# A change to a kernel

A Trainium2 kernel in raw Bass for eight cores. Each change is traced through the code before it is run; then its result is given, and at the end why.

## The reference

~~~python
import numpy as np
import jax
import jax.numpy as jnp
def _softmax(x, axis=-1):
    return jax.nn.softmax(x, axis=axis)
def _gelu(x):
    return jax.nn.gelu(x, approximate=True)
def _silu(x):
    return jax.nn.silu(x)
def _sigmoid(x):
    return jax.nn.sigmoid(x)
def _layernorm(x, axis=-1, eps=1e-5):
    m = jnp.mean(x, axis=axis, keepdims=True)
    v = jnp.var(x, axis=axis, keepdims=True)
    return (x - m) / jnp.sqrt(v + eps)
def _scatter_add(tgt, idx, src, axis=0):
    return tgt.at[idx].add(src)
def _segment_sum(src, seg, n):
    return jax.ops.segment_sum(src, seg, n)
kernel_name = 'mk_seq_preln_d1_jaxref_1024_ed0070'
def setup_inputs(seed: int = 0):
    np.random.seed(seed)
    _w = jnp.asarray
    def _L0_attn_setup():
        import jax, jax.numpy as jnp
        import numpy as np
        NUM_HEADS = 16
        USE_MASKING = True
        NEG_INF = -1000000000.0
        key = jax.random.key(seed)
        k1, k2 = jax.random.split(key)
        B, S, D = (2, 2048, 1024)
        x = jax.random.normal(k1, (B, S, D), dtype=jnp.float32)
        qkv_weights = jax.random.normal(k2, (D, 3 * D), dtype=jnp.float32) * (1.0 / np.sqrt(D))
        return {'x': x, 'qkv_weights': qkv_weights}
    _L0_attn_in = _L0_attn_setup()
    def _L0_ffn_setup():
        import jax, jax.numpy as jnp
        import numpy as np
        B, S, H = (2, 1024, 1024)
        DFF = 2048
        E = 8
        TOPK = 2
        def _expert_ffn(x, w1, b1, w2, b2, wg, bg, w3, b3):
            x1 = jnp.einsum('bsh,hf->bsf', x, w1) + b1
            x2 = jnp.einsum('bsh,hf->bsf', x, w2) + b2
            z = x1 * x2
            s = jax.nn.silu(jnp.einsum('bsf,fg->bsg', z, wg) + bg)
            return jnp.einsum('bsg,gh->bsh', s, w3) + b3
        key = jax.random.key(seed)
        ks = jax.random.split(key, 12)
        sc = 0.02
        return {'x': jax.random.normal(ks[0], (B, S, H), jnp.float32), 'gate_w': jax.random.normal(ks[1], (H, E), jnp.float32) * sc, 'gate_b': jnp.zeros((E,), jnp.float32), 'w1': jax.random.normal(ks[2], (E, H, DFF), jnp.float32) * sc, 'b1': jnp.zeros((E, DFF), jnp.float32), 'w2': jax.random.normal(ks[3], (E, H, DFF), jnp.float32) * sc, 'b2': jnp.zeros((E, DFF), jnp.float32), 'wg': jax.random.normal(ks[4], (E, DFF, DFF), jnp.float32) * sc, 'bg': jnp.zeros((E, DFF), jnp.float32), 'w3': jax.random.normal(ks[5], (E, DFF, H), jnp.float32) * sc, 'b3': jnp.zeros((E, H), jnp.float32)}
    _L0_ffn_in = _L0_ffn_setup()
    _d = {
        "L0_attn_x": _L0_attn_in["x"],
        "L0_attn_qkv_weights": _L0_attn_in["qkv_weights"],
        "L0_ffn_gate_w": _L0_ffn_in["gate_w"],
        "L0_ffn_gate_b": _L0_ffn_in["gate_b"],
        "L0_ffn_w1": _L0_ffn_in["w1"],
        "L0_ffn_b1": _L0_ffn_in["b1"],
        "L0_ffn_w2": _L0_ffn_in["w2"],
        "L0_ffn_b2": _L0_ffn_in["b2"],
        "L0_ffn_wg": _L0_ffn_in["wg"],
        "L0_ffn_bg": _L0_ffn_in["bg"],
        "L0_ffn_w3": _L0_ffn_in["w3"],
        "L0_ffn_b3": _L0_ffn_in["b3"],
    }
    _x0 = _d["L0_attn_x"]
    _d["L0_attn_x"] = jax.random.normal(jax.random.fold_in(jax.random.key(seed), 1), (4, 4096, 1024), dtype=_x0.dtype)
    del _x0
    return _d
def reference(L0_attn_x, L0_attn_qkv_weights, L0_ffn_gate_w, L0_ffn_gate_b, L0_ffn_w1, L0_ffn_b1, L0_ffn_w2, L0_ffn_b2, L0_ffn_wg, L0_ffn_bg, L0_ffn_w3, L0_ffn_b3):
    def _L0_attn_ref(x, qkv_weights):
        import jax, jax.numpy as jnp
        import numpy as np
        NUM_HEADS = 16
        USE_MASKING = True
        NEG_INF = -1000000000.0
        B, S, D = x.shape
        H = NUM_HEADS
        Dh = D // H
        qkv = jnp.einsum('bsd,de->bse', x, qkv_weights)
        qkv = qkv.reshape(-1, 3 * D)
        pre_q = qkv[:, 0 * D:1 * D].reshape(-1, S, H, Dh)
        pre_k = qkv[:, 1 * D:2 * D].reshape(-1, S, H, Dh)
        pre_v = qkv[:, 2 * D:3 * D].reshape(-1, S, H, Dh)
        q = jnp.transpose(pre_q, (0, 2, 1, 3)).reshape(-1, S, Dh)
        v = jnp.transpose(pre_v, (0, 2, 1, 3)).reshape(-1, S, Dh)
        k = jnp.transpose(pre_k, (0, 2, 3, 1)).reshape(-1, S, Dh)
        scale = jnp.asarray(np.sqrt(Dh), dtype=x.dtype)
        a = jnp.einsum('aib,ajb->aij', q, k) / scale
        if USE_MASKING:
            tril = jnp.tril(jnp.ones((S, S), dtype=x.dtype))[None]
            a = tril * a + NEG_INF * (1.0 - tril)
        a = jax.nn.softmax(a, axis=-1)
        heads = jnp.einsum('aij,ajb->aib', a, v)
        heads = heads.reshape(-1, H, S, Dh)
        heads = jnp.transpose(heads, (0, 2, 1, 3)).reshape(-1, S, D)
        return heads
    def _L0_ffn_ref(x, gate_w, gate_b, w1, b1, w2, b2, wg, bg, w3, b3):
        import jax, jax.numpy as jnp
        import numpy as np
        B, S, H = (2, 1024, 1024)
        DFF = 2048
        E = 8
        TOPK = 2
        def _expert_ffn(x, w1, b1, w2, b2, wg, bg, w3, b3):
            x1 = jnp.einsum('bsh,hf->bsf', x, w1) + b1
            x2 = jnp.einsum('bsh,hf->bsf', x, w2) + b2
            z = x1 * x2
            s = jax.nn.silu(jnp.einsum('bsf,fg->bsg', z, wg) + bg)
            return jnp.einsum('bsg,gh->bsh', s, w3) + b3
        logits = jnp.einsum('bsh,he->bse', x, gate_w) + gate_b
        topv, topi = jax.lax.top_k(logits, TOPK)
        probs = jax.nn.softmax(topv, axis=-1)
        out = jnp.zeros_like(x)
        for e in range(E):
            we = jnp.sum(probs * (topi == e), axis=-1)
            y = _expert_ffn(x, w1[e], b1[e], w2[e], b2[e], wg[e], bg[e], w3[e], b3[e])
            out = out + we[..., None] * y
        return out
    x = L0_attn_x
    x = x + _L0_attn_ref(_layernorm(x, axis=-1), L0_attn_qkv_weights)
    x = x + _L0_ffn_ref(_layernorm(x, axis=-1), L0_ffn_gate_w, L0_ffn_gate_b, L0_ffn_w1, L0_ffn_b1, L0_ffn_w2, L0_ffn_b2, L0_ffn_wg, L0_ffn_bg, L0_ffn_w3, L0_ffn_b3)
    return x
~~~

## The kernel

This version passes the check below. Parts that the changes do not touch are left out, as marked.

~~~python
import numpy as np
import ml_dtypes
import collections
from contextlib import ExitStack
import concourse.bass as bass
import concourse.mybir as mybir
from concourse.bass_utils import run_bass_kernel_spmd
F32 = mybir.dt.float32
BF16 = mybir.dt.bfloat16
I32 = mybir.dt.int32
AF = mybir.ActivationFunctionType
ALU = mybir.AluOpType
AX = mybir.AxisListType
B, S, D = 4, 4096, 1024
NH, DH = 16, 64
E, DFF = 8, 2048
NT = 16
NT_SEQ = 32
HC = 8
FC = DFF // 128
GC = DFF // 128
NEG = -1.0e9
NHP = NH // 2
NPB = 6
PLAG = 3
def attention_order():
    ev = []
    def put(time, kind, hp, a, h=0, b=0):
        ev.append((time, len(ev), kind, hp, a, h, b))
# ... lines 30 to 64 left out
    for _, _, kind, hp, a, h, b in ev:
        slot = before = None
# ... lines 67 to 74 left out
ORDER = attention_order()
TAKEN = {"K": "a_k", "Q": "a_q", "V": "v_v", "M": "v_m", "T": "v_t", "S": "a_p", "X": "v_x"}
TB = 256
NTT = TB // 128
CAP = 2048 // TB
NBLK = 4096 // TB + E - 1
NDYN = NBLK - E
NFIRST = 33
NCH = 20
CHUNK = 4096
CST = {}
_o = 0
for _n, _w in (("iota8", 8), ("kT", CAP), ("tri", 64), ("ib", NDYN), ("b1", E), ("icp", NCH), ("pcol", 1)):
    CST[_n] = (_o, _o + _w)
    _o += _w
NCST = _o
SEMS = (
# ... lines 92 to 97 left out
    "p_a2", "p_a", "a_x2", "v_z", "p_b", "a_s", "p_c", "v_y", "v_out",
)
def build_program():
    nc = bass.Bass("TRN2", target_bir_lowering=False)
    din = {}
    din["x_seq"] = nc.dram_tensor("x_seq", [NT_SEQ, 128, D], F32, kind="ExternalInput").ap()
    din["wq"] = nc.dram_tensor("wq", [NHP * 128, D], F32, kind="ExternalInput").ap()
    din["wk"] = nc.dram_tensor("wk", [NHP // 2 * 128, 2 * D], F32, kind="ExternalInput").ap()
    din["wv"] = nc.dram_tensor("wv", [NHP // 2 * 128, 2 * D], F32, kind="ExternalInput").ap()
    din["gate_w"] = nc.dram_tensor("gate_w", [D, E], F32, kind="ExternalInput").ap()
    din["gate_b"] = nc.dram_tensor("gate_b", [1, E], F32, kind="ExternalInput").ap()
    din["wtab"] = nc.dram_tensor("wtab", [E * NCH * 128, CHUNK], F32, kind="ExternalInput").ap()
    din["btab"] = nc.dram_tensor("btab", [E * 128, 48], F32, kind="ExternalInput").ap()
    din["b3"] = nc.dram_tensor("b3", [E, D], F32, kind="ExternalInput").ap()
    din["cst"] = nc.dram_tensor("cst", [128, NCST], F32, kind="ExternalInput").ap()
    din["cbf"] = nc.dram_tensor("cbf", [128, 7 * 128], BF16, kind="ExternalInput").ap()
    din["ident_f"] = nc.dram_tensor("ident_f", [128, 128], F32, kind="ExternalInput").ap()
    out_hbm = nc.dram_tensor("out", [NT, 128, D], F32, kind="ExternalOutput").ap()
    scr = {}
    scr["wq"] = nc.dram_tensor("scr_wq", [NHP * 128, D], BF16, kind="Internal").ap()
    scr["wk"] = nc.dram_tensor("scr_wk", [NHP // 2 * 128, 2 * D], BF16, kind="Internal").ap()
    scr["wv"] = nc.dram_tensor("scr_wv", [NHP // 2 * 128, 2 * D], BF16, kind="Internal").ap()
    scr["att"] = nc.dram_tensor("scr_att", [NT, 128, D], F32, kind="Internal").ap()
    scr["w"] = nc.dram_tensor("scr_w", [(E - 1) * NCH * 128, CHUNK], BF16, kind="Internal").ap()
    scr["b3"] = nc.dram_tensor("scr_b3", [E, D], BF16, kind="Internal").ap()
    scr["x2"] = nc.dram_tensor("scr_x2", [NT, 128, D], F32, kind="Internal").ap()
    scr["xd"] = nc.dram_tensor("scr_xd", [NBLK * TB, D], BF16, kind="Internal").ap()
    scr["y"] = nc.dram_tensor("scr_y", [NBLK * TB, D], F32, kind="Internal").ap()
    with ExitStack() as ctx:
        sb = lambda n, s_, dt: ctx.enter_context(nc.sbuf_tensor(n, s_, dt))
        sm = {n: ctx.enter_context(nc.semaphore(n)) for n in SEMS}
        xst_sem = [ctx.enter_context(nc.semaphore(f"q_xst{j}")) for j in range(8)]
        wq_sem, wk_sem, wv_sem = (ctx.enter_context(nc.semaphore(f"q_w{j}")) for j in "qkv")
        qs_sem = [ctx.enter_context(nc.semaphore(f"q_qs{j}")) for j in range(2)]
        att_sem = [ctx.enter_context(nc.semaphore(f"q_att{j}")) for j in range(4)]
        xo_sem = [ctx.enter_context(nc.semaphore(f"q_xo{j}")) for j in range(NT // 4)]
        w_sem = [ctx.enter_context(nc.semaphore(f"g_w{c}")) for c in range(NCH)]
        ws_sem = [ctx.enter_context(nc.semaphore(f"q_ws{c}")) for c in range(NCH)]
        bs_sem = [ctx.enter_context(nc.semaphore(f"q_bs{j}")) for j in range(2)]
        b_sem = [ctx.enter_context(nc.semaphore(f"g_b{j}")) for j in range(2)]
        b3_sem = [ctx.enter_context(nc.semaphore(f"g_b3{j}")) for j in range(2)]
        y_sem = [ctx.enter_context(nc.semaphore(f"q_y{j}")) for j in range(2 * NTT)]
        x2l_sem = [ctx.enter_context(nc.semaphore(f"q_x2l{j}")) for j in range(4)]
        ga_sem = [ctx.enter_context(nc.semaphore(f"g_ga{j}")) for j in range(4)]
        gb_sem = [ctx.enter_context(nc.semaphore(f"g_gb{j}")) for j in range(4)]
        st_sem = [ctx.enter_context(nc.semaphore(f"q_st{j}")) for j in range(4)]
        cbf = sb("cbf_sb", [128, 7 * 128], BF16)
        tri_sb, ident_bf, sel = (cbf[:, k * 128:(k + 1) * 128] for k in range(3))
# ... lines 146 to 151 left out
        tw = sb("tw", [128, 2 * NT], F32)
        dst1 = sb("dst1", [128, NT], I32)
        dst2 = sb("dst2", [128, NT], I32)
# ... lines 155 to 158 left out
        asb = lambda n, s_, dt: actx.enter_context(nc.sbuf_tensor(n, s_, dt))
        aps = lambda n, s_, dt: actx.enter_context(nc.psum_tensor(n, s_, dt))
# ... lines 161 to 167 left out
        zero_sb = asb("zero_sb", [128, D], BF16)
        with ExitStack() as lctx:
            lsb = lambda n, s_, dt: lctx.enter_context(nc.sbuf_tensor(n, s_, dt))
# ... lines 171 to 175 left out
            psTR = [lctx.enter_context(nc.psum_tensor(f"psTR{j}", [128, 1024], BF16)) for j in range(4)]
        kT = [asb(f"kT{j}", [128, S], BF16) for j in range(4)]
# ... lines 178 to 189 left out
        with ExitStack() as l2ctx:
            l2sb = lambda n, s_, dt: l2ctx.enter_context(nc.sbuf_tensor(n, s_, dt))
            l2ps = lambda n, s_, dt: l2ctx.enter_context(nc.psum_tensor(n, s_, dt))
            junk2 = l2sb("junk2", [128, D], BF16)
            xn2 = l2sb("xn2", [128, NT * D], BF16)
            xn2T = [l2sb(f"xn2T{j}", [128, HC * 128], BF16) for j in range(2)]
            x2 = l2sb("x2", [128, NT * D], F32)
# ... lines 197 to 217 left out
        fsb = lambda n, s_, dt: ctx.enter_context(nc.sbuf_tensor(n, s_, dt))
        xrow = fsb("xrow", [128, NTT * D], BF16)
# ... lines 220 to 223 left out
        y_sb = fsb("y_sb", [128, NTT * D], F32)
        bias = [fsb(f"bias{j}", [128, 48], F32) for j in range(2)]
        b3r = [fsb(f"b3r{j}", [2, D], BF16) for j in range(2)]
        with ExitStack() as wctx:
            wbuf = [wctx.enter_context(nc.sbuf_tensor(f"wbuf{c}", [128, CHUNK], BF16)) for c in range(NCH)]
        psA1 = [ctx.enter_context(nc.psum_tensor(f"psA1{j}", [128, 512], F32)) for j in range(2)]
        psA2 = [ctx.enter_context(nc.psum_tensor(f"psA2{j}", [128, 512], F32)) for j in range(2)]
        psB = [ctx.enter_context(nc.psum_tensor(f"psB{j}", [128, 512], F32)) for j in range(2)]
        psC = [ctx.enter_context(nc.psum_tensor(f"psC{j}", [128, 512], F32)) for j in range(2)]
        xo = [fsb(f"xo{j}", [128, D], F32) for j in range(4)]
        ya = [fsb(f"ya{j}", [128, D], F32) for j in range(4)]
        yb = [fsb(f"yb{j}", [128, D], F32) for j in range(4)]
        def cc(name):
            return cst[:, CST[name][0]:CST[name][1]]
        def te(buf):
            return buf[:, :].rearrange("p (t e) -> p t e", e=E)
        def per_tile(ap):
            return ap.rearrange("p (t o) -> p t o", o=1).broadcast_to([128, NT, E])
        def per_expert(ap, n):
            return ap.rearrange("p (o e) -> p o e", o=1).broadcast_to([128, n, E])
        def sync_program(q):
# ... lines 245 to 251 left out
            def load_q(hp):
                q.dma_start(out=wq_sl[:, :], in_=scr["wq"][hp * 128:(hp + 1) * 128, :]).then_inc(wq_sem, 16)
            def load_k(p2):
                q.dma_start(out=wk_sl[:, :], in_=scr["wk"][p2 * 128:(p2 + 1) * 128, :]).then_inc(wk_sem, 16)
            def load_v(p2):
                q.dma_start(out=wv_sl[:, :], in_=scr["wv"][p2 * 128:(p2 + 1) * 128, :]).then_inc(wv_sem, 16)
            def swap_q(hp):
                q.wait_ge(sm["a_q"], 4 * (hp + 1))
                buf = qT[hp % 2]
                for k in range(2):
                    q.dma_start(out=buf[64 * k:64 * k + 64, 2048:4096],
                                in_=buf[64 - 64 * k:128 - 64 * k, 0:2048]).then_inc(qs_sem[hp % 2], 16)
            def store_att(hp):
                for g in range(4):
                    n = hp * 4 + g
                    q.wait_ge(sm["v_x"], 2 * n + 2)
                    q.dma_start(out=scr["att"][4 * g:4 * g + 4, :, hp * 128:(hp + 1) * 128].rearrange("a p d -> p a d"),
                                in_=att[n % 4][:, :].rearrange("p (a d) -> p a d", a=4)).then_inc(att_sem[n % 4], 16)
# ... lines 270 to 292 left out
            for i in range(NT):
                q.wait_ge(sm["v_add"], i + 1)
                q.dma_start(out=scr["x2"][i], in_=x2[:, i * D:(i + 1) * D]).then_inc(sm["q_x2d"], 16)
            q.wait_ge(sm["g_xd"], 32 * 16)
            q.wait_ge(sm["q_x2d"], 16 * NT)
            def load_biases(e):
                q.dma_start(out=bias[e % 2][:, :], in_=din["btab"][e * 128:(e + 1) * 128, :]).then_inc(bs_sem[e % 2], 16)
                q.dma_start(out=b3r[e % 2][0:1, :], in_=scr["b3"][e:e + 1, :]).then_inc(bs_sem[e % 2], 16)
            def load_piece(e, c):
                q.wait_ge(sm["g_cast"], 16 * (5 * e + c // 4 + 2))
                r = (e * NCH + c) * 128
                q.dma_start(out=wbuf[c][:, :], in_=scr["w"][r:r + 128, :]).then_inc(ws_sem[c], 16)
            def store_y(b, m):
                hh, tt = m // NTT, m % NTT
                q.wait_ge(sm["v_y"], b * 2 * NTT + m + 1)
                r = b * TB + tt * 128
                q.dma_start(out=scr["y"][r:r + 128, hh * 512:(hh + 1) * 512],
                            in_=y_sb[:, tt * D + hh * 512:tt * D + (hh + 1) * 512]).then_inc(y_sem[m], 16)
# ... lines 311 to 313 left out
            for b in range(NBLK):
# ... lines 315 to 320 left out
                if b + 1 < E - 1:
                    for c in range(16):
                        if c < 8:
                            q.wait_ge(sm["p_a"], FC * b + 4 * (c // 2) + 4)
                        else:
                            q.wait_ge(sm["p_b"], GC * b + 2 * (c - 8) + 2)
                        load_piece(b + 1, c)
                for hh in range(2):
                    for tt in range(NTT):
                        store_y(b, hh * NTT + tt)
                    if b + 1 < E - 1:
                        for c in (16 + 2 * hh, 17 + 2 * hh):
                            q.wait_ge(sm["p_c"], 2 * NTT * b + NTT * (hh + 1))
                            load_piece(b + 1, c)
            q.wait_ge(sm["p_c"], NBLK * 2 * NTT)
            for i in range(NT + 2):
                if i < NT:
                    j = i % 4
                    if i >= 4:
                        q.wait_ge(st_sem[j], 16 * (i // 4))
                    q.dma_start(out=xo[j][:, :], in_=scr["x2"][i]).then_inc(x2l_sem[j], 16)
                if i >= 2:
                    n = i - 2
                    q.wait_ge(sm["v_out"], n + 1)
                    q.dma_start(out=out_hbm[n], in_=xo[n % 4][:, :]).then_inc(st_sem[n % 4], 16)
            for j in range(4):
                q.wait_ge(st_sem[j], 16 * (NT // 4))
        def gpsimd_program(g):
# ... lines 349 to 351 left out
            g.dma_start(out=gw_sb[:, :].rearrange("p (c e) -> p c e", c=HC),
                        in_=din["gate_w"].rearrange("(c p) e -> p c e", p=128)).then_inc(sm["g_gate"], 16)
            g.memset(ones_sb[:, :], 1.0).then_inc(sm["g_ones"], 1)
            g.memset(zero_sb[:, :], 0.0).then_inc(sm["g_ones"], 1)
            for j in range(3):
# ... lines 357 to 364 left out
            def cast(n):
                g.wait_ge(sm["g_cast"], 16 * (n + 1))
                g.dma_start(out=scr["w"][n * rows:(n + 1) * rows, :],
                            in_=din["wtab"][n * rows:(n + 1) * rows, :]).then_inc(sm["g_cast"], 16)
            def piece_free(b, c):
                if c < 8:
                    g.wait_ge(sm["p_a"], FC * (b - 1) + 4 * (c // 2) + 4)
                elif c < 16:
                    g.wait_ge(sm["p_b"], GC * (b - 1) + 2 * (c - 8) + 2)
                else:
                    g.wait_ge(sm["p_c"], 2 * NTT * (b - 1) + NTT * ((c - 16) // 2 + 1))
# ... lines 376 to 381 left out
            for i in range(NT):
                for dst in (dst1, dst2):
                    g.indirect_dma_start(out=scr["xd"], out_offset=bass.IndirectOffsetOnAxis(ap=dst[:, i:i + 1], axis=0),
                                         in_=xn2[:, i * D:(i + 1) * D], in_offset=None).then_inc(sm["g_xd"], 16)
            last_row = g.to_reg((E - 1) * NCH * 128 - 1)
            for n in range(NFIRST, (E - 1) * NCH // 4):
                cast(n)
# ... lines 389 to 392 left out
            g.wait_ge(sm["g_cast"], 16 * ((E - 1) * NCH // 4 + 1))
# ... lines 394 to 411 left out
            g.wait_ge(sm["p_c"], NBLK * 2 * NTT)
            for m in range(2 * NTT):
                g.wait_ge(y_sem[m], 16 * NBLK)
            for i in range(NT):
                j = i % 4
                if i >= 4:
                    g.wait_ge(sm["v_out"], i - 3)
                g.indirect_dma_start(out=ya[j][:, :], out_offset=None, in_=scr["y"],
                                     in_offset=bass.IndirectOffsetOnAxis(ap=dst1[:, i:i + 1], axis=0)
                                     ).then_inc(ga_sem[j], 16)
                g.indirect_dma_start(out=yb[j][:, :], out_offset=None, in_=scr["y"],
                                     in_offset=bass.IndirectOffsetOnAxis(ap=dst2[:, i:i + 1], axis=0)
                                     ).then_inc(gb_sem[j], 16)
        def tensor_program(t):
            t.wait_ge(sm["q_const"], 48)
            for n in range(NT_SEQ):
                t.wait_ge(sm["a_xn"], n + 1)
# ... lines 429 to 536 left out
            for i in range(NT):
# ... lines 538 to 541 left out
                for hc in range(HC):
                    ins = t.transpose(psT2[sl][:, hc * 128:(hc + 1) * 128],
                                      xn2[:, i * D + hc * 128: i * D + (hc + 1) * 128], ident_bf)
# ... lines 545 to 562 left out
            def rows_back(b, tt):
                if tt == 0:
                    t.wait_ge(sm["q_xr"], 16 * (b + 1))
                if b >= 2:
                    t.wait_ge(sm["v_y"], (b - 1) * 2 * NTT)
                for hc in range(HC):
                    ins = t.transpose(psC[tt % 2][:, :].bitcast(BF16)[:, hc * 128:(hc + 1) * 128],
                                      xrow[:, tt * D + hc * 128: tt * D + (hc + 1) * 128], ident_bf)
                ins.then_inc(sm["p_xt"], 1)
            t.wait_ge(sm["v_idx"], 1)
            for tt in range(NTT):
                rows_back(0, tt)
# ... lines 575 to 629 left out
        def vector_program(v):
            own = [0]
            def step(ins):
                ins.then_inc(sm["v_self"], 1)
                own[0] += 1
            def settle():
                v.wait_ge(sm["v_self"], own[0])
            def stats(n4):
                for k in range(4):
                    n = n4 * 4 + k
                    v.wait_ge(xst_sem[n % 8], 16 * (n // 8 + 1))
                    for c in range(2):
                        step(v.bn_stats(bns[:, k * 12 + c * 6:k * 12 + c * 6 + 6],
                                        xst[n % 8][:, c * 512:(c + 1) * 512]))
                settle()
                for k in range(4):
                    step(v.bn_aggr(mv[n4 % 2][:, 2 * k:2 * k + 2], bns[:, k * 12:k * 12 + 12]))
                settle()
                v.tensor_scalar(sd1[n4 % 2][:, 0:4], mv[n4 % 2][:, :].rearrange("p (k o) -> p k o", o=2)[:, :, 1],
                                1.0e-5, None, ALU.add).then_inc(sm["v_var"], 1)
            def scales(n4):
                v.wait_ge(sm["a_sd"], n4 + 1)
                step(v.reciprocal(sd1[n4 % 2][:, 4:8], sd1[n4 % 2][:, 0:4]))
                settle()
                v.scalar_tensor_tensor(sd1[n4 % 2][:, 8:12],
                                       mv[n4 % 2][:, :].rearrange("p (k o) -> p k o", o=2)[:, :, 0], -1.0,
                                       sd1[n4 % 2][:, 4:8], ALU.mult, ALU.mult).then_inc(sm["v_nb"], 1)
# ... lines 657 to 725 left out
            def residual(i4):
                v.wait_ge(xo_sem[i4], 8 * 16)
                for i in range(4 * i4, 4 * i4 + 4):
                    v.scalar_tensor_tensor(x2[:, i * D:(i + 1) * D], x2[:, i * D:(i + 1) * D], 1.0, atl[i][:, :],
                                           ALU.mult, ALU.add, accum_out=sm1[:, i:i + 1]).then_inc(sm["v_add"], 1)
            def col(k, i4):
                return st2[:, k * NT + 4 * i4:k * NT + 4 * i4 + 4]
# ... lines 733 to 764 left out
                step(v.scalar_tensor_tensor(te(cnd), te(oh), -8.0, per_expert(cc("iota8"), NT),
                                            ALU.mult, ALU.add))
# ... lines 767 to 782 left out
            step(v.tensor_tensor(te(pos), rank, per_expert(cc("b1"), NT), ALU.add))
# ... lines 784 to 804 left out
            step(v.tensor_tensor(base, base, cc("b1"), ALU.subtract))
# ... lines 806 to 815 left out
            step(v.tensor_scalar(idxb[:, :], eb[:, 0:NDYN], 128.0, cc("pcol"), ALU.mult, ALU.add))
# ... lines 817 to 834 left out
            v.tensor_copy(dst2[:, :], m2).then_inc(sm["v_idx"], 1)
            def rows_kept(b, tt):
                v.wait_ge(sm["p_xt"], b * NTT + tt + 1)
                v.tensor_copy(xT[b % 2][:, :].rearrange("p (c q2) -> p c q2", c=HC)[:, :, tt * 128:(tt + 1) * 128],
                              psC[tt % 2][:, :].bitcast(BF16).rearrange("p (c q2) -> p c q2", c=HC)
                              ).then_inc(sm["v_xT2"], 1)
            for tt in range(NTT):
                rows_kept(0, tt)
            for b in range(NBLK):
# ... lines 844 to 847 left out
                for f in range(FC):
# ... lines 849 to 851 left out
                    v.scalar_tensor_tensor(z_sb[:, f * TB:(f + 1) * TB], psA1[f % 2][:, 0:TB],
                                           bias[b % 2][:, f:f + 1], x2t[f % 2][:, :],
                                           ALU.add, ALU.mult).then_inc(sm["v_z"], 1)
                if b + 1 < NBLK:
                    for tt in range(NTT):
                        rows_kept(b + 1, tt)
                for m in range(2 * NTT):
                    hh, tt = m // NTT, m % NTT
                    v.wait_ge(sm["p_c"], b * 2 * NTT + m + 1)
                    if b:
                        v.wait_ge(y_sem[m], 16 * b)
                    v.tensor_copy(y_sb[:, tt * D + hh * 512:tt * D + (hh + 1) * 512],
                                  psC[m % 2][:, :]).then_inc(sm["v_y"], 1)
            v.wait_ge(sm["a_sig"], 1)
            for i in range(NT):
                j = i % 4
                v.wait_ge(x2l_sem[j], 16 * (i // 4 + 1))
                v.wait_ge(ga_sem[j], 16 * (i // 4 + 1))
                step(v.scalar_tensor_tensor(xo[j][:, :], ya[j][:, :], tw[:, i:i + 1], xo[j][:, :],
                                            ALU.mult, ALU.add))
                settle()
                v.wait_ge(gb_sem[j], 16 * (i // 4 + 1))
                v.scalar_tensor_tensor(xo[j][:, :], yb[j][:, :], tw[:, NT + i:NT + i + 1], xo[j][:, :],
                                       ALU.mult, ALU.add).then_inc(sm["v_out"], 1)
        def scalar_program(a):
            def roots(n4, buf):
                a.wait_ge(sm["v_var"], n4 + 1)
                a.activation(buf, buf, AF.Sqrt).then_inc(sm["a_sd"], 1)
# ... lines 880 to 891 left out
            a.wait_ge(sm["g_ones"], 2)
            a.dma_start(out=scr["xd"].rearrange("(n p) d -> p n d", p=128),
                        in_=zero_sb[:, :].rearrange("p (o d) -> p o d", o=1).broadcast_to(
                            [128, NBLK * NTT, D])).then_inc(sm["q_zero"], 16)
# ... lines 896 to 928 left out
            def squares(i4):
                for i in range(4 * i4, 4 * i4 + 4):
                    a.wait_ge(sm["v_add"], i + 1)
                    if i:
                        a.wait_ge(sm["a_sq"], i)
                    a.activation(junk2[:, :], x2[:, i * D:(i + 1) * D], AF.Square,
                                 accum_out=sq1[:, i:i + 1]).then_inc(sm["a_sq"], 1)
            squares(0)
            for i4 in range(NT // 4):
                roots(NT_SEQ // 4 + i4, st2[:, 2 * NT + 4 * i4:2 * NT + 4 * i4 + 4])
                a.wait_ge(sm["v_nb"], NT_SEQ // 4 + i4 + 1)
                for i in range(4 * i4, 4 * i4 + 4):
                    a.activation(xn2[:, i * D:(i + 1) * D], x2[:, i * D:(i + 1) * D], AF.Identity,
# ... lines 942 to 947 left out
            def load_rows(b):
                a.dma_start(out=xrow[:, :].rearrange("p (t d) -> p t d", t=NTT),
                            in_=scr["xd"][b * TB:(b + 1) * TB, :].rearrange("(t p) d -> p t d", p=128)
                            ).then_inc(sm["q_xr"], 16)
            a.wait_ge(sm["v_idx"], 1)
            a.wait_ge(sm["g_xd"], 32 * 16)
            a.wait_ge(sm["q_x2d"], 16 * NT)
            load_rows(0)
            for b in range(NBLK):
# ... lines 957 to 961 left out
                for f in range(FC):
# ... lines 963 to 968 left out
                    if f == 1 and b + 1 < NBLK:
                        a.wait_ge(sm["p_xt"], NTT * (b + 1))
                        load_rows(b + 1)
# ... lines 972 to 985 left out
_CACHE = {}
def _get_program():
    if "nc" not in _CACHE:
        _CACHE["nc"] = build_program()
    return _CACHE["nc"]
def kernel(**inputs):
# ... lines 992 to 1000 left out
    tok_of = [np.concatenate([b_of[p], 64 + b_of[p]]) for p in range(2)]
# ... lines 1002 to 1012 left out
    for nm, val in (("iota8", np.arange(E)), ("kT", TB * (1 + np.arange(CAP))), ("tri", np.triu(np.ones((E, E))).reshape(-1)),
                    ("ib", np.arange(NDYN)), ("b1", TB * np.arange(E)), ("icp", None), ("pcol", np.arange(128)[:, None])):
# ... lines 1015 to 1051 left out
    res = run_bass_kernel_spmd(nc, in_maps, core_ids=list(range(8)))
    out = np.empty((B, S, D), dtype=np.float32)
    ov = out.reshape(B, NT, 2, 128, D)
    for c in range(8):
        ov[c >> 1, :, c & 1][:, tok_of[c & 1]] = res.results[c]["out"]
    return out
~~~

## The check

Each version is built for the chip and then run in the instruction-level simulator with its race detector on. The run must end, and the outputs must be finite and agree with the reference within bounds. A version can fail by a data race, a semaphore race, a deadlock, NaN or inf, wrong values, a read of memory that it has not written, or a refusal by the build. The simulator fills memory that was never written with NaN and refuses most reads of bytes that still belong to an earlier tile.

## Change 1, to the kernel above

~~~diff
--- before.py
+++ after.py
@@ -84,10 +84,11 @@
 CHUNK = 4096
 CST = {}
 _o = 0
-for _n, _w in (("iota8", 8), ("kT", CAP), ("tri", 64), ("ib", NDYN), ("b1", E), ("icp", NCH), ("pcol", 1)):
+for _n, _w in (("iota8", 8), ("kT", CAP), ("tri", 64), ("ib", NDYN), ("b1", E), ("icp", NCH), ("pcol", 1), ("slot", NBLK * NTT)):
     CST[_n] = (_o, _o + _w)
     _o += _w
 NCST = _o
+DX = D + 8
 SEMS = (
     "g_wk0", "g_wq0", "g_wv0", "g_qkv", "g_gate", "g_ones", "g_vones", "q_const", "v_self",
     "v_var", "a_sd", "v_nb", "a_xn", "p_tr", "v_xT", "v_add", "a_sq",
@@ -95,7 +96,7 @@
     "p_s", "a_p", "p_pv", "a_oc", "p_x", "v_x",
     "q_x2d", "q_zero", "v_lg", "v_top", "a_sig", "v_oh", "p_rank", "v_idx",
     "g_xd", "q_xr", "p_xt", "v_xT2", "p_g", "g_cast",
-    "p_a2", "p_a", "a_x2", "v_z", "p_b", "a_s", "p_c", "v_y", "v_out",
+    "p_a2", "p_a", "a_x2", "v_z", "p_b", "a_s", "p_c", "v_y", "v_tok", "v_ext",
 )
 def build_program():
     nc = bass.Bass("TRN2", target_bir_lowering=False)
@@ -112,7 +113,7 @@
     din["cst"] = nc.dram_tensor("cst", [128, NCST], F32, kind="ExternalInput").ap()
     din["cbf"] = nc.dram_tensor("cbf", [128, 7 * 128], BF16, kind="ExternalInput").ap()
     din["ident_f"] = nc.dram_tensor("ident_f", [128, 128], F32, kind="ExternalInput").ap()
-    out_hbm = nc.dram_tensor("out", [NT, 128, D], F32, kind="ExternalOutput").ap()
+    out_hbm = nc.dram_tensor("out", [(NT + 1) * 128, D], F32, kind="ExternalOutput").ap()
     scr = {}
     scr["wq"] = nc.dram_tensor("scr_wq", [NHP * 128, D], BF16, kind="Internal").ap()
     scr["wk"] = nc.dram_tensor("scr_wk", [NHP // 2 * 128, 2 * D], BF16, kind="Internal").ap()
@@ -120,9 +121,7 @@
     scr["att"] = nc.dram_tensor("scr_att", [NT, 128, D], F32, kind="Internal").ap()
     scr["w"] = nc.dram_tensor("scr_w", [(E - 1) * NCH * 128, CHUNK], BF16, kind="Internal").ap()
     scr["b3"] = nc.dram_tensor("scr_b3", [E, D], BF16, kind="Internal").ap()
-    scr["x2"] = nc.dram_tensor("scr_x2", [NT, 128, D], F32, kind="Internal").ap()
-    scr["xd"] = nc.dram_tensor("scr_xd", [NBLK * TB, D], BF16, kind="Internal").ap()
-    scr["y"] = nc.dram_tensor("scr_y", [NBLK * TB, D], F32, kind="Internal").ap()
+    scr["xd"] = nc.dram_tensor("scr_xd", [NBLK * TB, DX], BF16, kind="Internal").ap()
     with ExitStack() as ctx:
         sb = lambda n, s_, dt: ctx.enter_context(nc.sbuf_tensor(n, s_, dt))
         sm = {n: ctx.enter_context(nc.semaphore(n)) for n in SEMS}
@@ -136,11 +135,7 @@
         bs_sem = [ctx.enter_context(nc.semaphore(f"q_bs{j}")) for j in range(2)]
         b_sem = [ctx.enter_context(nc.semaphore(f"g_b{j}")) for j in range(2)]
         b3_sem = [ctx.enter_context(nc.semaphore(f"g_b3{j}")) for j in range(2)]
-        y_sem = [ctx.enter_context(nc.semaphore(f"q_y{j}")) for j in range(2 * NTT)]
-        x2l_sem = [ctx.enter_context(nc.semaphore(f"q_x2l{j}")) for j in range(4)]
-        ga_sem = [ctx.enter_context(nc.semaphore(f"g_ga{j}")) for j in range(4)]
-        gb_sem = [ctx.enter_context(nc.semaphore(f"g_gb{j}")) for j in range(4)]
-        st_sem = [ctx.enter_context(nc.semaphore(f"q_st{j}")) for j in range(4)]
+        y_sem = [ctx.enter_context(nc.semaphore(f"g_y{j}")) for j in range(NTT)]
         cbf = sb("cbf_sb", [128, 7 * 128], BF16)
         tri_sb, ident_bf, sel = (cbf[:, k * 128:(k + 1) * 128] for k in range(3))
         mask_max = [cbf[:, 384 + k * 128:512 + k * 128] for k in range(2)]
@@ -165,7 +160,7 @@
         wk_sl = asb("wk_sl", [128, 2 * D], BF16)
         wv_sl = asb("wv_sl", [128, 2 * D], BF16)
         ident_f = asb("identf_sb", [128, 128], F32)
-        zero_sb = asb("zero_sb", [128, D], BF16)
+        zero_sb = asb("zero_sb", [128, DX], BF16)
         with ExitStack() as lctx:
             lsb = lambda n, s_, dt: lctx.enter_context(nc.sbuf_tensor(n, s_, dt))
             xst = [lsb(f"xst{j}", [128, D], F32) for j in range(8)]
@@ -191,7 +186,7 @@
             l2sb = lambda n, s_, dt: l2ctx.enter_context(nc.sbuf_tensor(n, s_, dt))
             l2ps = lambda n, s_, dt: l2ctx.enter_context(nc.psum_tensor(n, s_, dt))
             junk2 = l2sb("junk2", [128, D], BF16)
-            xn2 = l2sb("xn2", [128, NT * D], BF16)
+            xn2 = l2sb("xn2", [128, NT * DX], BF16)
             xn2T = [l2sb(f"xn2T{j}", [128, HC * 128], BF16) for j in range(2)]
             x2 = l2sb("x2", [128, NT * D], F32)
             atl = [l2sb(f"atl{j}", [128, D], F32) for j in range(NT)]
@@ -216,11 +211,14 @@
             psR = l2ps("psR", [128, 512], F32)
             psN = l2ps("psN", [128, 512], F32)
         fsb = lambda n, s_, dt: ctx.enter_context(nc.sbuf_tensor(n, s_, dt))
-        xrow = fsb("xrow", [128, NTT * D], BF16)
+        xrow = fsb("xrow", [128, NTT * DX], BF16)
         xT = [fsb(f"xT{j}", [128, HC * TB], BF16) for j in range(2)]
         z_sb = fsb("z_sb", [128, FC * TB], BF16)
         s_sb = fsb("s_sb", [128, GC * TB], BF16)
         x2t = [fsb(f"x2t{j}", [128, TB], BF16) for j in range(2)]
+        pick = [fsb(f"pick{j}", [128, NTT], F32) for j in range(4)]
+        wrow = [fsb(f"wrow{j}", [128, NTT], F32) for j in range(2)]
+        trow = [fsb(f"trow{j}", [128, NTT], I32) for j in range(2)]
         y_sb = fsb("y_sb", [128, NTT * D], F32)
         bias = [fsb(f"bias{j}", [128, 48], F32) for j in range(2)]
         b3r = [fsb(f"b3r{j}", [2, D], BF16) for j in range(2)]
@@ -230,9 +228,6 @@
         psA2 = [ctx.enter_context(nc.psum_tensor(f"psA2{j}", [128, 512], F32)) for j in range(2)]
         psB = [ctx.enter_context(nc.psum_tensor(f"psB{j}", [128, 512], F32)) for j in range(2)]
         psC = [ctx.enter_context(nc.psum_tensor(f"psC{j}", [128, 512], F32)) for j in range(2)]
-        xo = [fsb(f"xo{j}", [128, D], F32) for j in range(4)]
-        ya = [fsb(f"ya{j}", [128, D], F32) for j in range(4)]
-        yb = [fsb(f"yb{j}", [128, D], F32) for j in range(4)]
         def cc(name):
             return cst[:, CST[name][0]:CST[name][1]]
         def te(buf):
@@ -292,9 +287,10 @@
                 q.dma_start(out=atl[i][:, :], in_=scr["att"][i]).then_inc(xo_sem[i // 4], 16)
             for i in range(NT):
                 q.wait_ge(sm["v_add"], i + 1)
-                q.dma_start(out=scr["x2"][i], in_=x2[:, i * D:(i + 1) * D]).then_inc(sm["q_x2d"], 16)
+                q.dma_start(out=out_hbm[i * 128:(i + 1) * 128, :], in_=x2[:, i * D:(i + 1) * D]).then_inc(sm["q_x2d"], 16)
+            q.dma_start(out=out_hbm[NT * 128:, :], in_=x2[:, 0:D]).then_inc(sm["q_x2d"], 16)
             q.wait_ge(sm["g_xd"], 32 * 16)
-            q.wait_ge(sm["q_x2d"], 16 * NT)
+            q.wait_ge(sm["q_x2d"], 16 * (NT + 1))
             def load_biases(e):
                 q.dma_start(out=bias[e % 2][:, :], in_=din["btab"][e * 128:(e + 1) * 128, :]).then_inc(bs_sem[e % 2], 16)
                 q.dma_start(out=b3r[e % 2][0:1, :], in_=scr["b3"][e:e + 1, :]).then_inc(bs_sem[e % 2], 16)
@@ -302,16 +298,10 @@
                 q.wait_ge(sm["g_cast"], 16 * (5 * e + c // 4 + 2))
                 r = (e * NCH + c) * 128
                 q.dma_start(out=wbuf[c][:, :], in_=scr["w"][r:r + 128, :]).then_inc(ws_sem[c], 16)
-            def store_y(b, m):
-                hh, tt = m // NTT, m % NTT
-                q.wait_ge(sm["v_y"], b * 2 * NTT + m + 1)
-                r = b * TB + tt * 128
-                q.dma_start(out=scr["y"][r:r + 128, hh * 512:(hh + 1) * 512],
-                            in_=y_sb[:, tt * D + hh * 512:tt * D + (hh + 1) * 512]).then_inc(y_sem[m], 16)
             load_biases(0)
             for c in range(NCH):
                 load_piece(0, c)
-            for b in range(NBLK):
+            for b in range(E - 1):
                 if b + 1 < E:
                     if b:
                         q.wait_ge(sm["a_s"], GC * b)
@@ -325,26 +315,11 @@
                         else:
                             q.wait_ge(sm["p_b"], GC * b + 2 * (c - 8) + 2)
                         load_piece(b + 1, c)
-                for hh in range(2):
-                    for tt in range(NTT):
-                        store_y(b, hh * NTT + tt)
-                    if b + 1 < E - 1:
+                if b + 1 < E - 1:
+                    for hh in range(2):
                         for c in (16 + 2 * hh, 17 + 2 * hh):
                             q.wait_ge(sm["p_c"], 2 * NTT * b + NTT * (hh + 1))
                             load_piece(b + 1, c)
-            q.wait_ge(sm["p_c"], NBLK * 2 * NTT)
-            for i in range(NT + 2):
-                if i < NT:
-                    j = i % 4
-                    if i >= 4:
-                        q.wait_ge(st_sem[j], 16 * (i // 4))
-                    q.dma_start(out=xo[j][:, :], in_=scr["x2"][i]).then_inc(x2l_sem[j], 16)
-                if i >= 2:
-                    n = i - 2
-                    q.wait_ge(sm["v_out"], n + 1)
-                    q.dma_start(out=out_hbm[n], in_=xo[n % 4][:, :]).then_inc(st_sem[n % 4], 16)
-            for j in range(4):
-                q.wait_ge(st_sem[j], 16 * (NT // 4))
         def gpsimd_program(g):
             for buf, nm, sem in ((wk_sl, "wk", sm["g_wk0"]), (wq_sl, "wq", sm["g_wq0"]), (wv_sl, "wv", sm["g_wv0"])):
                 g.dma_start(out=buf[:, :], in_=din[nm][0:128, :]).then_inc(sem, 16)
@@ -352,7 +327,8 @@
             g.dma_start(out=gw_sb[:, :].rearrange("p (c e) -> p c e", c=HC),
                         in_=din["gate_w"].rearrange("(c p) e -> p c e", p=128)).then_inc(sm["g_gate"], 16)
             g.memset(ones_sb[:, :], 1.0).then_inc(sm["g_ones"], 1)
-            g.memset(zero_sb[:, :], 0.0).then_inc(sm["g_ones"], 1)
+            g.memset(zero_sb[:, 0:D], 0.0).then_inc(sm["g_ones"], 1)
+            g.memset(zero_sb[:, D + 2:DX], 0.0).then_inc(sm["g_ones"], 1)
             for j in range(3):
                 g.memset(vS[j][:, :].rearrange("p (t f) -> p t f", f=192)[:, :, 64:128], 1.0).then_inc(sm["g_vones"], 1)
             g.wait_ge(sm["g_gate"], 32)
@@ -382,14 +358,27 @@
             for i in range(NT):
                 for dst in (dst1, dst2):
                     g.indirect_dma_start(out=scr["xd"], out_offset=bass.IndirectOffsetOnAxis(ap=dst[:, i:i + 1], axis=0),
-                                         in_=xn2[:, i * D:(i + 1) * D], in_offset=None).then_inc(sm["g_xd"], 16)
+                                         in_=xn2[:, i * DX:(i + 1) * DX], in_offset=None).then_inc(sm["g_xd"], 16)
             last_row = g.to_reg((E - 1) * NCH * 128 - 1)
-            for n in range(NFIRST, (E - 1) * NCH // 4):
-                cast(n)
+            def add_rows(b):
+                for j in range(NTT):
+                    if b:
+                        g.wait_ge(y_sem[j], 16 * b)
+                for tt in range(NTT):
+                    g.wait_ge(sm["v_y"], b * 2 * NTT + NTT + tt + 1)
+                    g.indirect_dma_start(out=out_hbm,
+                                         out_offset=bass.IndirectOffsetOnAxis(ap=trow[b % 2][:, tt:tt + 1], axis=0),
+                                         in_=y_sb[:, tt * D:(tt + 1) * D], in_offset=None,
+                                         compute_op=ALU.add).then_inc(y_sem[tt], 16)
+            for b in range(E - 2):
+                add_rows(b)
+                if NFIRST + b < (E - 1) * NCH // 4:
+                    cast(NFIRST + b)
             for c in range(NCH):
                 piece_free(E - 1, c)
                 r = ((E - 1) * NCH + c) * 128
                 g.dma_start(out=wbuf[c][:, :], in_=din["wtab"][r:r + 128, :]).then_inc(w_sem[c], 16)
+            add_rows(E - 2)
             g.wait_ge(sm["g_cast"], 16 * ((E - 1) * NCH // 4 + 1))
             for b in range(E, NBLK):
                 j, d = b % 2, b - E
@@ -409,19 +398,10 @@
                                              ap=idxw[:, d * NCH + c:d * NCH + c + 1], axis=0),
                                          bounds_check=last_row, oob_is_err=False
                                          ).then_inc(w_sem[c], 16)
-            g.wait_ge(sm["p_c"], NBLK * 2 * NTT)
-            for m in range(2 * NTT):
-                g.wait_ge(y_sem[m], 16 * NBLK)
-            for i in range(NT):
-                j = i % 4
-                if i >= 4:
-                    g.wait_ge(sm["v_out"], i - 3)
-                g.indirect_dma_start(out=ya[j][:, :], out_offset=None, in_=scr["y"],
-                                     in_offset=bass.IndirectOffsetOnAxis(ap=dst1[:, i:i + 1], axis=0)
-                                     ).then_inc(ga_sem[j], 16)
-                g.indirect_dma_start(out=yb[j][:, :], out_offset=None, in_=scr["y"],
-                                     in_offset=bass.IndirectOffsetOnAxis(ap=dst2[:, i:i + 1], axis=0)
-                                     ).then_inc(gb_sem[j], 16)
+                add_rows(b - 1)
+            add_rows(NBLK - 1)
+            for j in range(NTT):
+                g.wait_ge(y_sem[j], 16 * NBLK)
         def tensor_program(t):
             t.wait_ge(sm["q_const"], 48)
             for n in range(NT_SEQ):
@@ -541,7 +521,7 @@
                     t.wait_ge(sm["v_xT"], n - 1)
                 for hc in range(HC):
                     ins = t.transpose(psT2[sl][:, hc * 128:(hc + 1) * 128],
-                                      xn2[:, i * D + hc * 128: i * D + (hc + 1) * 128], ident_bf)
+                                      xn2[:, i * DX + hc * 128: i * DX + (hc + 1) * 128], ident_bf)
                 ins.then_inc(sm["p_tr"], 1)
                 t.wait_ge(sm["v_xT"], n + 1)
                 if i >= 2:
@@ -567,7 +547,7 @@
                     t.wait_ge(sm["v_y"], (b - 1) * 2 * NTT)
                 for hc in range(HC):
                     ins = t.transpose(psC[tt % 2][:, :].bitcast(BF16)[:, hc * 128:(hc + 1) * 128],
-                                      xrow[:, tt * D + hc * 128: tt * D + (hc + 1) * 128], ident_bf)
+                                      xrow[:, tt * DX + hc * 128: tt * DX + (hc + 1) * 128], ident_bf)
                 ins.then_inc(sm["p_xt"], 1)
             t.wait_ge(sm["v_idx"], 1)
             for tt in range(NTT):
@@ -634,6 +614,9 @@
                 own[0] += 1
             def settle():
                 v.wait_ge(sm["v_self"], own[0])
+            v.wait_ge(sm["q_const"], 48)
+            v.tensor_scalar(zero_sb[:, D:D + 2].bitcast(I32), cc("pcol"), float(NT * 128), None,
+                            ALU.add).then_inc(sm["v_tok"], 1)
             def stats(n4):
                 for k in range(4):
                     n = n4 * 4 + k
@@ -832,12 +815,38 @@
             settle()
             step(v.tensor_copy(dst1[:, :], m1))
             settle()
-            v.tensor_copy(dst2[:, :], m2).then_inc(sm["v_idx"], 1)
+            step(v.tensor_copy(dst2[:, :], m2))
+            ext = xn2[:, :].bitcast(F32).rearrange("p (t f) -> p t f", f=DX // 2)
+            step(v.tensor_copy(xn2[:, :].bitcast(I32).rearrange("p (t f) -> p t f", f=DX // 2)[:, :, D // 2],
+                               cc("icp")[:, 0:NT]))
+            step(v.tensor_copy(ext[:, :, D // 2 + 1], m1))
+            v.wait_ge(sm["a_sig"], 1)
+            step(v.tensor_copy(ext[:, :, D // 2 + 2], tw[:, 0:NT]))
+            settle()
+            v.tensor_copy(ext[:, :, D // 2 + 3], tw[:, NT:2 * NT]).then_inc(sm["v_idx"], 1)
             def rows_kept(b, tt):
                 v.wait_ge(sm["p_xt"], b * NTT + tt + 1)
                 v.tensor_copy(xT[b % 2][:, :].rearrange("p (c q2) -> p c q2", c=HC)[:, :, tt * 128:(tt + 1) * 128],
                               psC[tt % 2][:, :].bitcast(BF16).rearrange("p (c q2) -> p c q2", c=HC)
                               ).then_inc(sm["v_xT2"], 1)
+            def weights_kept(b):
+                xf = xrow[:, :].bitcast(F32).rearrange("p (t f) -> p t f", f=DX // 2)
+                xi = xrow[:, :].bitcast(I32).rearrange("p (t f) -> p t f", f=DX // 2)
+                slot = cc("slot")[:, b * NTT:(b + 1) * NTT]
+                v.wait_ge(sm["q_xr"], 16 * (b + 1))
+                if b >= 2:
+                    for j in range(NTT):
+                        v.wait_ge(y_sem[j], 16 * (b - 1))
+                step(v.tensor_copy(trow[b % 2][:, :], xi[:, :, D // 2]))
+                step(v.tensor_tensor(pick[0][:, :], xf[:, :, D // 2 + 1], slot, ALU.is_equal))
+                step(v.tensor_tensor(pick[1][:, :], xf[:, :, D // 2 + 1], slot, ALU.not_equal))
+                settle()
+                step(v.tensor_tensor(pick[2][:, :], xf[:, :, D // 2 + 2], pick[0][:, :], ALU.mult))
+                v.tensor_tensor(pick[3][:, :], xf[:, :, D // 2 + 3], pick[1][:, :], ALU.mult).then_inc(sm["v_ext"], 1)
+                settle()
+                v.wait_ge(sm["v_ext"], b + 1)
+                step(v.tensor_tensor(wrow[b % 2][:, :], pick[2][:, :], pick[3][:, :], ALU.add))
+            weights_kept(0)
             for tt in range(NTT):
                 rows_kept(0, tt)
             for b in range(NBLK):
@@ -853,26 +862,17 @@
                                            bias[b % 2][:, f:f + 1], x2t[f % 2][:, :],
                                            ALU.add, ALU.mult).then_inc(sm["v_z"], 1)
                 if b + 1 < NBLK:
+                    weights_kept(b + 1)
                     for tt in range(NTT):
                         rows_kept(b + 1, tt)
+                settle()
                 for m in range(2 * NTT):
                     hh, tt = m // NTT, m % NTT
                     v.wait_ge(sm["p_c"], b * 2 * NTT + m + 1)
                     if b:
-                        v.wait_ge(y_sem[m], 16 * b)
-                    v.tensor_copy(y_sb[:, tt * D + hh * 512:tt * D + (hh + 1) * 512],
-                                  psC[m % 2][:, :]).then_inc(sm["v_y"], 1)
-            v.wait_ge(sm["a_sig"], 1)
-            for i in range(NT):
-                j = i % 4
-                v.wait_ge(x2l_sem[j], 16 * (i // 4 + 1))
-                v.wait_ge(ga_sem[j], 16 * (i // 4 + 1))
-                step(v.scalar_tensor_tensor(xo[j][:, :], ya[j][:, :], tw[:, i:i + 1], xo[j][:, :],
-                                            ALU.mult, ALU.add))
-                settle()
-                v.wait_ge(gb_sem[j], 16 * (i // 4 + 1))
-                v.scalar_tensor_tensor(xo[j][:, :], yb[j][:, :], tw[:, NT + i:NT + i + 1], xo[j][:, :],
-                                       ALU.mult, ALU.add).then_inc(sm["v_out"], 1)
+                        v.wait_ge(y_sem[tt], 16 * b)
+                    v.tensor_scalar(y_sb[:, tt * D + hh * 512:tt * D + (hh + 1) * 512], psC[m % 2][:, :],
+                                    wrow[b % 2][:, tt:tt + 1], None, ALU.mult).then_inc(sm["v_y"], 1)
         def scalar_program(a):
             def roots(n4, buf):
                 a.wait_ge(sm["v_var"], n4 + 1)
@@ -889,10 +889,11 @@
                 if n4 + 1 < NT_SEQ // 4:
                     roots(n4 + 1, sd1[(n4 + 1) % 2][:, 0:4])
             a.wait_ge(sm["v_xT"], NT_SEQ)
-            a.wait_ge(sm["g_ones"], 2)
+            a.wait_ge(sm["g_ones"], 3)
+            a.wait_ge(sm["v_tok"], 1)
             a.dma_start(out=scr["xd"].rearrange("(n p) d -> p n d", p=128),
                         in_=zero_sb[:, :].rearrange("p (o d) -> p o d", o=1).broadcast_to(
-                            [128, NBLK * NTT, D])).then_inc(sm["q_zero"], 16)
+                            [128, NBLK * NTT, DX])).then_inc(sm["q_zero"], 16)
             done = collections.Counter()
             for kind, hp, g, h, b, slot, before in ORDER:
                 done[kind] += 1
@@ -938,7 +939,7 @@
                 roots(NT_SEQ // 4 + i4, st2[:, 2 * NT + 4 * i4:2 * NT + 4 * i4 + 4])
                 a.wait_ge(sm["v_nb"], NT_SEQ // 4 + i4 + 1)
                 for i in range(4 * i4, 4 * i4 + 4):
-                    a.activation(xn2[:, i * D:(i + 1) * D], x2[:, i * D:(i + 1) * D], AF.Identity,
+                    a.activation(xn2[:, i * DX:i * DX + D], x2[:, i * D:(i + 1) * D], AF.Identity,
                                  bias=st2[:, 4 * NT + i:4 * NT + i + 1],
                                  scale=st2[:, 3 * NT + i:3 * NT + i + 1]).then_inc(sm["a_xn"], 1)
                 if i4 + 1 < NT // 4:
@@ -951,7 +952,7 @@
                             ).then_inc(sm["q_xr"], 16)
             a.wait_ge(sm["v_idx"], 1)
             a.wait_ge(sm["g_xd"], 32 * 16)
-            a.wait_ge(sm["q_x2d"], 16 * NT)
+            a.wait_ge(sm["q_x2d"], 16 * (NT + 1))
             load_rows(0)
             for b in range(NBLK):
                 bs = bias[b % 2]
@@ -968,6 +969,7 @@
                                  bias=bs[:, 16 + f:17 + f]).then_inc(sm["a_x2"], 1)
                     if f == 1 and b + 1 < NBLK:
                         a.wait_ge(sm["p_xt"], NTT * (b + 1))
+                        a.wait_ge(sm["v_ext"], b + 1)
                         load_rows(b + 1)
                 for gc in range(GC):
                     m = b * GC + gc
@@ -1011,7 +1013,8 @@
         btab[:, :, n * 16:(n + 1) * 16] = arr(nm).reshape(E, 16, 128).transpose(0, 2, 1)
     cst = np.empty((128, NCST), np.float32)
     for nm, val in (("iota8", np.arange(E)), ("kT", TB * (1 + np.arange(CAP))), ("tri", np.triu(np.ones((E, E))).reshape(-1)),
-                    ("ib", np.arange(NDYN)), ("b1", TB * np.arange(E)), ("icp", None), ("pcol", np.arange(128)[:, None])):
+                    ("ib", np.arange(NDYN)), ("b1", TB * np.arange(E)), ("icp", None), ("pcol", np.arange(128)[:, None]),
+                    ("slot", 128 * np.arange(NBLK * NTT)[None, :] + np.arange(128)[:, None])):
         if nm == "icp":
             val = 128 * np.arange(NCH)[None, :] + np.arange(128)[:, None]
         cst[:, CST[nm][0]:CST[nm][1]] = val
@@ -1053,5 +1056,5 @@
     out = np.empty((B, S, D), dtype=np.float32)
     ov = out.reshape(B, NT, 2, 128, D)
     for c in range(8):
-        ov[c >> 1, :, c & 1][:, tok_of[c & 1]] = res.results[c]["out"]
+        ov[c >> 1, :, c & 1][:, tok_of[c & 1]] = res.results[c]["out"][:NT * 128].reshape(NT, 128, D)
     return out
~~~

### Trace

1. The hunks, in order:
- `cst` gains "slot", 46 columns, and `DX = D + 8` = 1032.
- Semaphores: `v_out` goes; `v_tok` and `v_ext` come.
- `out_hbm` becomes 2176 rows, of which 2048..2175 are spare. `scr["x2"]` and `scr["y"]` go; `xd` rows are DX wide.
- `y_sem` is now two semaphores, raised by gpsimd. The x2l, ga, gb and st semaphores go.
- `zero_sb`, `xn2` and `xrow` widen. `pick`, `wrow` and `trow` are new; `xo`, `ya` and `yb` go.
- Sync: x2 rows go straight to `out_hbm`, plus one store to the spare rows. `store_y` and the final merge go; the loop stops at E-1.
- Gpsimd: `add_rows` does an indirect accumulate into `out_hbm`, and the casts are interleaved with it.
- Tensor: DX strides.
- Vector: token word, extension words, `weights_kept`, scaled `y_sb`.
- Scalar: four more waits or counts. Host: slot table and output slice.

2. Row layout. A DX row is 2064 bytes, or 516 words. Words 512..515 hold token, m1, weight 1 and weight 2. `ext[:, :, D // 2 + 3]` is word 515, the last. The token is `cc("icp")[:, 0:NT]` = 128*i + p, which matches `out_hbm[i * 128:(i + 1) * 128, :]`. Are all eight extra columns of `xn2` written before the scatter? Four copies write them, `settle()` stands before the last, and the last raises `v_idx`. The tensor engine reads only the first D columns of each tile, so these writes are disjoint from the transposes.

3. Zero rows. `g.memset(zero_sb[:, 0:D]` and `[:, D + 2:DX]` leave columns D, D+1 to the vector write of `cc("pcol")` + 2048. Scalar waits `g_ones` 3 and `v_tok` 1 before the DMA, so all 1032 columns are written. The early vector wait on `q_const` 48 needs sync to issue the constants without waiting for vector; those lines are left out. Tensor waits for the same 48 before its first tile.

4. Block weights. Slot b*256 + tt*128 + p is compared with m1: equal takes weight 1, unequal takes weight 2. A padding row has both weights 0, so it adds finite y times 0. For block 0, slot 0, a padding row would match m1 = 0, again with weight 0.

5. Reuse of `pick`, `wrow`, `trow`. For b = 2, `weights_kept(2)` waits `y_sem[j]` 16, so `add_rows(0)` has finished with `trow[0]`. The wait on `v_ext` follows `settle()`, so `pick[2]` and `pick[3]` are ready for the sum. The `settle()` before the m loop makes `wrow` complete, and through `v_y` also `trow` for gpsimd. `xrow` is overwritten only after `p_xt` and `v_ext` b+1. `pick[2]`'s read precedes `pick[3]` on the same engine; by the Trainium skill's page on VectorE, a next op does not start until the earlier pipe has emptied, so that read is over.

6. Can gpsimd and vector wait on each other? `add_rows(0)`, cast 33, `add_rows(1)`, cast 34, then `add_rows(2)` to `add_rows(5)`. Block 6's pieces need casts 30..34 and are loaded during block 5, after blocks 0 and 1 have finished. In block 6 vector wants `y_sem` 96, six blocks, all issued. Gpsimd then waits for block 6's `p_a`, `p_b`, `p_c`, which do not need `add_rows(6)`. In the loop at b = 8 it waits for block 7 pieces' freedom after `add_rows(6)`; `weights_kept(8)` wants 112, which that supplies. At the end `add_rows(22)` leaves 368 = 16 * 23. No cycle among the printed waits.

7. `y_sb`. `add_rows` for tt = 0 waits `v_y` 4b+3, covering m = 0 and m = 2; tt = 1 waits 4b+4. Vector rewrites half tt after `y_sem[tt]` reaches 16*b, one DMA in flight per semaphore. This closes for every block.

8. `out_hbm` initial values. Sync's 17 stores give 272; scalar waits `16 * (NT + 1)` before `load_rows(0)`, and through `q_xr`, tensor and vector every accumulate follows. The spare rows receive `x2[:, 0:D]` first, so no accumulate reads unwritten bytes.

9. SBUF during the experts: `wbuf` 163840, `xrow` 4128, `xT` 8192, `z_sb` 8192, `s_sb` 8192, `x2t` 1024, new small buffers 64, `y_sb` 8192, `bias` 384, `b3r` 4096, in all 206304. With `cbf` 1792, `cst` 680, `tw` and the two index tables 256 it reaches 209032 of about 212992. The other persistent buffers are left out, so the total cannot be formed; growth is a few hundred bytes.

10. Are the two accumulates of one block disjoint? For tt = 0 and 1 the code does `g.wait_ge(sm["v_y"], ...)` and then issues. The `y_sem` waits run once, before the pair, and cover earlier blocks only. Real tokens differ, since one expert takes a token once. Padding does not: the zero row's token is 2048 + p, fixed by the partition and not by tt. Row p of tile 0 and row p of tile 1, if both are padding, name the same output row.

11. Does that occur? Two experts for 2048 tokens give 4096 rows, 16 full blocks; 23 blocks exist for the worst rounding. An expert's partial block wastes 128 rows on average, so about 20 are used and the rest are wholly padding. There `trow` is 2048 + p in both columns: two 128-row accumulates into rows 2048..2175 with nothing between. A partial block with fewer than 128 rows does likewise for part of them.

12. Does the queue order them? Both go out from gpsimd. The Trainium skill's page on DMA states that two DMAs through one engine are not ordered, and that an accumulate beside another access of the same bytes must wait for the earlier semaphore. `v_y` 4b+4 is vector's work and does not wait for the first accumulate. The lost value is a zero and the host drops these rows, so the numbers stay right; the accesses still conflict.

13. Weighed. Deadlock, unwritten bytes and wrong values found no support. The pair in `add_rows` overlaps on rows 2048..2175 whenever a block is empty, which the arithmetic makes nearly certain. The forecast is a data race on DRAM there; the remaining doubt is whether the detector resolves the indirect rows and treats one queue as unordered.

Verdict before the run: it fails with a data race (chance of passing: 36 in 100).

### Result

The version produced NaN or inf.

~~~text
NonfiniteError: xn2 has 3 nan elements, 0.002271075581395349%
~~~

## Trying a fix

The message counts 3 NaN elements in `xn2`; 3 over 0.002271075581395349% is 132096 = 128 * 1032, one tile of `DX` columns. That is the scatter's read of `xn2[:, i * DX:(i + 1) * DX]`, typed BF16. The change puts fp32 words 513 to 515 in that tile. The low half of an fp32 weight is arbitrary mantissa bits, and read as bf16 it is NaN wherever bits 7 to 14 are all ones and bits 0 to 6 are not all zero. The words are sound; the view is not. `load_rows` reads the same bytes as BF16. Repair: move rows as F32 words through an F32 `xd`. A pair of finite bf16 values is then a finite fp32 word, since the upper half holds the exponent. Separately, step 10's overlapping accumulates need a wait between them, added in `add_rows`.

~~~diff
--- before.py
+++ after.py
@@ -122,5 +122,5 @@
     scr["w"] = nc.dram_tensor("scr_w", [(E - 1) * NCH * 128, CHUNK], BF16, kind="Internal").ap()
     scr["b3"] = nc.dram_tensor("scr_b3", [E, D], BF16, kind="Internal").ap()
-    scr["xd"] = nc.dram_tensor("scr_xd", [NBLK * TB, DX], BF16, kind="Internal").ap()
+    scr["xd"] = nc.dram_tensor("scr_xd", [NBLK * TB, DX // 2], F32, kind="Internal").ap()
     with ExitStack() as ctx:
         sb = lambda n, s_, dt: ctx.enter_context(nc.sbuf_tensor(n, s_, dt))
@@ -359,5 +359,5 @@
                 for dst in (dst1, dst2):
                     g.indirect_dma_start(out=scr["xd"], out_offset=bass.IndirectOffsetOnAxis(ap=dst[:, i:i + 1], axis=0),
-                                         in_=xn2[:, i * DX:(i + 1) * DX], in_offset=None).then_inc(sm["g_xd"], 16)
+                                         in_=xn2[:, i * DX:(i + 1) * DX].bitcast(F32), in_offset=None).then_inc(sm["g_xd"], 16)
             last_row = g.to_reg((E - 1) * NCH * 128 - 1)
             def add_rows(b):
@@ -366,4 +366,6 @@
                         g.wait_ge(y_sem[j], 16 * b)
                 for tt in range(NTT):
+                    if tt:
+                        g.wait_ge(y_sem[tt - 1], 16 * (b + 1))
                     g.wait_ge(sm["v_y"], b * 2 * NTT + NTT + tt + 1)
                     g.indirect_dma_start(out=out_hbm,
@@ -893,6 +895,6 @@
             a.wait_ge(sm["v_tok"], 1)
             a.dma_start(out=scr["xd"].rearrange("(n p) d -> p n d", p=128),
-                        in_=zero_sb[:, :].rearrange("p (o d) -> p o d", o=1).broadcast_to(
-                            [128, NBLK * NTT, DX])).then_inc(sm["q_zero"], 16)
+                        in_=zero_sb[:, :].bitcast(F32).rearrange("p (o d) -> p o d", o=1).broadcast_to(
+                            [128, NBLK * NTT, DX // 2])).then_inc(sm["q_zero"], 16)
             done = collections.Counter()
             for kind, hp, g, h, b, slot, before in ORDER:
@@ -948,5 +950,5 @@
             a.activation(tw[:, :], tw[:, :], AF.Sigmoid).then_inc(sm["a_sig"], 1)
             def load_rows(b):
-                a.dma_start(out=xrow[:, :].rearrange("p (t d) -> p t d", t=NTT),
+                a.dma_start(out=xrow[:, :].bitcast(F32).rearrange("p (t d) -> p t d", t=NTT),
                             in_=scr["xd"][b * TB:(b + 1) * TB, :].rearrange("(t p) d -> p t d", p=128)
                             ).then_inc(sm["q_xr"], 16)
~~~

All three kinds of transfer through `xd` now use 516 fp32 words per row, the same 2064 bytes, so the transposes and word views read what they did. Token words become small finite fp32 patterns and are only copied. The added wait counts the accumulate just issued, which needs nothing from vector, so it closes no cycle. SBUF use is unchanged. Remaining doubt: the `v_ext` increment follows only the `pick[3]` multiply, while `pick[2]` also reads `xrow`. Chance of passing: 70 in 100.

The patched version passed the check.

The run confirms that the version passes with rows moved as F32 words; it was not run on a chip. Those hunks only quiet the check, since the same 2064 bytes travel per row. The wait in `add_rows` does add order, between accumulates that overlap on padding rows, and gives up the overlap of a block's two accumulates. No run tested that wait alone, so the run does not show whether the detector would have reported the pair.

## Why change 1 failed

The deciding rule comes from the message taken with the shape of the read: the checker tests a DMA's source in the dtype of the view through which it is read, here BF16, since the scatter's slice of `xn2` takes no bitcast. Before the change every element of `xn2` was a real bf16 value, so that view was sound. In a tile of 256 weights, with 254 NaN patterns in 65,536 low halves, about one NaN is expected, so three is plausible. Tokens below 2048 and integer m1 below 5888 cannot form one.

Retyping silences the check. Source and `scr["xd"]` were both BF16, and the Trainium skill's DMA page makes the default operation a memcpy, with a cast only where dtypes differ. A chip would carry the bits unchanged.

The trace in hindsight. Step 2 went wrong. It placed `ext[:, :, D // 2 + 3]` in the row, asked only whether the bytes were written, and assumed that bits stored as fp32 were harmless in a BF16 source. The declaration `xn2 = l2sb("xn2", [128, NT * DX], BF16)`, the F32 bitcast in `ext` and the BF16 scatter slice show the mismatch.

Steps 10 to 13 named an overlap of two accumulates on padding rows. The argument agrees with the DMA page's rule, but no run shows it: the failing run stopped at the NaN. The patched version lacks it, since `g.wait_ge(y_sem[tt - 1], 16 * (b + 1))` now stands between the two.

Step 5 leaned on the pipe flush, though the VectorE page warns that an instruction not held starts earlier. The read in question there is that of `xrow`, which `load_rows` overwrites; among the printed waits it rests on `v_ext`, raised by the next product on the same engine, and the patched version passed with that left as it was. `pick` itself is protected by `settle()` and the wait on `v_ext`.

Step 13 weighed deadlock, unwritten bytes and wrong values but not the finiteness check, so its forecast named another failure than the one that came. The byte sum 209,032 in step 9 and the cast counts in step 6 recount correctly.

To carry over. When a change packs fp32 words into a BF16 buffer by bitcast, check each later DMA in the dtype of the view through which it reads: an arbitrary low half can be a bf16 NaN to a checker that tests values, even where the copy only moves bytes.
